# A change to a kernel

A Trainium2 kernel in raw Bass. Each change is traced through the code before it is run; then its result is given, and at the end why.

## The inputs

The reference program's inputs, by name, type and shape:

~~~text
x: float32 [16, 128, 256]
ctx_2048: float32 [16, 128, 256]
g_xattn: float32 [2]
g_ffn: float32 [2]
L0_xattn_Wq: float32 [256, 256]
L0_xattn_bq: float32 [256]
L0_xattn_Wkv: float32 [256, 512]
L0_xattn_bkv: float32 [512]
L0_xattn_Wp: float32 [256, 256]
L0_xattn_bp: float32 [256]
L0_ffn_w_norm: float32 [256]
L0_ffn_w_router: float32 [256, 32]
L0_ffn_w_gate: float32 [32, 256, 176]
L0_ffn_w_up: float32 [32, 256, 176]
L0_ffn_w_down: float32 [32, 176, 256]
L0_ffn_sw_gate: float32 [256, 704]
L0_ffn_sw_up: float32 [256, 704]
L0_ffn_sw_down: float32 [704, 256]
L0_ffn_w_shared_gate: float32 [256, 1]
L1_xattn_time_decay: float32 [256]
L1_xattn_time_first: float32 [256]
L1_ffn_gate_w: float32 [256, 8]
L1_ffn_w_gate: float32 [8, 256, 176]
L1_ffn_w_up: float32 [8, 256, 176]
L1_ffn_w_down: float32 [8, 176, 256]
L1_ffn_sw_gate: float32 [256, 352]
L1_ffn_sw_up: float32 [256, 352]
L1_ffn_sw_down: float32 [352, 256]
~~~

## The kernel

This version passes the check below. Parts that the changes do not touch are left out, as marked.

~~~python
from contextlib import ExitStack, contextmanager
import numpy as np
import concourse.bass as bass
from concourse import mybir
ALU = mybir.AluOpType
ACT = mybir.ActivationFunctionType
AX = mybir.AxisListType
F32 = mybir.dt.float32
BF16 = mybir.dt.bfloat16
F16 = mybir.dt.float16
U8 = mybir.dt.uint8
U16 = mybir.dt.uint16
U32 = mybir.dt.uint32
ds = bass.ds
P = 128
ROUND = 12582912.0
LN_EPS = 1e-5
RMS_EPS = 1e-6
FAR = float(1 << 20)
class Mark:
    def __init__(self, name, rel, loop):
        self.name, self.rel, self.loop = name, rel, loop
class Loop:
    def __init__(self, number, i, n, per, start):
        self.number, self.i, self.n, self.per, self.start, self.open = number, i, n, per, start, True
class Ledger:
    HEAD_START = 1024
    def __init__(self, nc, ctx):
        self.nc = nc
        self.engines = {"pe": nc.tensor, "dve": nc.vector, "act": nc.scalar, "pool": nc.gpsimd, "sp": nc.sync}
        self.sem = {n: ctx.enter_context(nc.semaphore(f"finished_{n}")) for n in ("pe", "dve", "act", "pool")}
        self.count = {n: self.HEAD_START for n in self.sem}
        self.loop = None
        self.loops = 0
        self.seen = {}
        for n in self.sem:
            self.engines[n].sem_inc(self.sem[n], self.HEAD_START)
    def done(self, name, instruction):
        self.count[name] += 1
        instruction.then_inc(self.sem[name], 1)
        return Mark(name, self.count[name], self.loop)
    def wait(self, waiter, marks, back=0):
# ... lines 43 to 49 left out
        for m in best.values():
# ... lines 51 to 62 left out
            else:
# ... lines 64 to 66 left out
                self.seen[key] = m.rel - back * lp.per[m.name]
            self.engines[waiter].wait_ge(self.sem[m.name], value)
    def run(self, name, after, build):
        self.wait(name, after)
        return self.done(name, build(self.engines[name]))
    @contextmanager
    def repeat(self, n, **per):
        per = {e: per.get(e, 0) for e in self.sem}
        start = dict(self.count)
        with self.nc.Fori(0, n) as i:
            self.loops += 1
            self.loop = Loop(self.loops, i, n, per, start)
            self.count = {e: 0 for e in self.sem}
            yield i
            assert self.count == per, f"counts in one iteration: {self.count}"
        self.loop.open = False
        self.loop = None
        self.count = {e: start[e] + n * per[e] for e in self.sem}
    def meet(self):
        marks = [Mark(n, self.count[n], None) for n in self.sem]
        for waiter in self.engines:
            self.wait(waiter, marks)
def program(nc, a, out, stop=None):
    x, ctx_in = a["x"], a["ctx_2048"]
    B, T, C = x.shape
    NT = B
    NTOK = NT * T
    H = 16
    HD = C // H
    CK = C // P
    NPAIR = H // 2
    KB = 64
    E0, K0, F0 = a["L0_ffn_w_gate"].shape[0], 4, a["L0_ffn_w_gate"].shape[2]
    CAP = 128
# ... lines 101 to 103 left out
    FC = F0 // 2
    G = 4
    NG = NT // G
    assert T == P and F0 == F1 and CK == 2 and NTOK == 2048
    dispatched = nc.dram_tensor("dispatched_rows", [E0 * CAP, C], F32).ap()
    answered = nc.dram_tensor("answered_rows", [E0 * CAP, C], F32).ap()
    NBLOCKS1 = -(-(NTOK * K1 // P + E1) // 8) * 8
    dispatched1 = nc.dram_tensor("dispatched_rows_1", [NBLOCKS1 * P, C], F32).ap()
    answered1 = nc.dram_tensor("answered_rows_1", [NBLOCKS1 * P, C], F32).ap()
    ZEROED = (E0 * CAP + NBLOCKS1 * P) // 512
    with ExitStack() as whole:
        led = Ledger(nc, whole)
        def sem(name):
            return whole.enter_context(nc.semaphore(name))
        def dve(after, build):
            return led.run("dve", after, build)
        def act(after, build):
            return led.run("act", after, build)
        def pool(after, build):
            return led.run("pool", after, build)
        def buffers(stack):
            return lambda name, shape, dt=F32: stack.enter_context(nc.sbuf_tensor(name, shape, dt))
        sb = buffers(whole)
        bank = whole.enter_context(nc.psum_tensor("bank", [P, 8, 512], F32))
        def flat(b0, b1):
            return bank[:, b0:b1, :].rearrange("p b n -> p (b n)")
        def matmuls(after, groups):
            led.wait("pe", after)
            for dst, terms in groups:
                for n, (lhsT, rhs) in enumerate(terms):
                    mm = nc.tensor.matmul(dst, lhsT, rhs, start=(n == 0), stop=(n == len(terms) - 1))
            return led.done("pe", mm)
        def transposes(after, pairs, ident):
            led.wait("pe", after)
            for dst, src in pairs:
                mm = nc.tensor.transpose(dst, src, ident)
            return led.done("pe", mm)
        def previous_iteration(waiter, *names):
            for n in names:
                led.wait(waiter, [Mark(n, led.loop.per[n], led.loop)], back=1)
# ... lines 144 to 164 left out
        with ExitStack() as attention:
# ... lines 166 to 173 left out
            with ExitStack() as prepare:
# ... lines 175 to 189 left out
                def fetch_tokens(g):
                    nc.sync.dma_start(x_sb[:, g * G:(g + 1) * G, :], xr[:, g * G:(g + 1) * G, :]).then_inc(s_x[g], 16)
                    nc.scalar.dma_start(ctx_sb[:, g * G:(g + 1) * G, :], cr[:, g * G:(g + 1) * G, :]).then_inc(s_ctx[g], 16)
# ... lines 193 to 212 left out
                m_z = pool([], lambda e: e.memset(zeros[:], 0.0))
                led.wait("sp", [m_z])
                for rows in [dispatched[512 * r:512 * (r + 1), :] for r in range(E0 * CAP // 512)] + \
                            [dispatched1[512 * r:512 * (r + 1), :] for r in range(NBLOCKS1 * P // 512)]:
                    nc.sync.dma_start(rows.rearrange("(p f) c -> p (f c)", p=P), zeros[:]).then_inc(s_zero, 16)
                m_eps = dve([], lambda e: e.memset(eps_ln[:], LN_EPS))
                dve([], lambda e: e.memset(eps_rms[:], RMS_EPS))
                def tile_stats(t, ready):
                    return dve(ready, lambda e: e.bn_stats(stats[:, t, :], x_sb[:, t, :]))
                def layer_stats(m, t0=0, t1=NT):
                    led.wait("dve", [m])
                    for t in range(t0, t1):
                        m = dve([], lambda e: e.bn_aggr(mv[:, t, :], stats[:, t, :]))
                    m = act([m, m_eps], lambda e: e.activation(std[:, t0:t1], mv[:, t0:t1, 1], ACT.Sqrt, bias=eps_ln[:], scale=1.0))
                    m = dve([m], lambda e: e.reciprocal(rstd[:, t0:t1], std[:, t0:t1]))
                    return dve([m], lambda e: e.scalar_tensor_tensor(nmr[:, t0:t1], mv[:, t0:t1, 0], -1.0, rstd[:, t0:t1], ALU.mult, ALU.mult))
                def first_stats(t0, t1):
                    for t in range(t0, t1):
                        if t % G == 0:
                            nc.vector.wait_ge(s_x[t // G], 16)
                        m = tile_stats(t, [])
                    return layer_stats(m, t0, t1)
# ... lines 235 to 240 left out
                M = {}
                def turned_in(src, banks, after):
                    return transposes(after, [(flat(*banks)[:, (c * G + k) * P:(c * G + k + 1) * P], src[:, k, c * P:(c + 1) * P])
                                              for c in range(CK) for k in range(G)], ident[:])
                def project(m_in, srcT, w, c0, bias, banks):
                    return matmuls(m_in, [(flat(*banks)[:, k * C:(k + 1) * C],
                                           [(ones_row[:], bias[:])] + [(srcT[:, c, k * P:(k + 1) * P], w[:, c, c0:c0 + C]) for c in range(CK)])
                                          for k in range(G)])
                def inputs(g):
                    led.wait("dve", [M.get(("turn x", g - 1)), first_stats(0, G) if g == 0 else m_stats])
                    for k in range(G):
                        t = g * G + k
                        m = dve([], lambda e: e.tensor_scalar(xn[:, k, :], x_sb[:, t, :], rstd[:, t:t + 1], nmr[:, t:t + 1], ALU.mult, ALU.add))
                    M["turn x", g] = turned_in(xn, (0, 2), [m, M.get(("v out", g - 1))])
                    M["x turned", g] = act([M["turn x", g], M.get(("q product", g - 1))],
                                           lambda e: e.copy(xnT[:].rearrange("p c n -> p (c n)"), flat(0, 2)))
                    nc.tensor.wait_ge(s_ctx[g], 16)
                    m = turned_in(ctx_sb[:, g * G:(g + 1) * G, :], (6, 8), [M.get(("k back", g - 2, 2)), M.get(("k back", g - 2, 3))])
                    M["c turned", g] = act([m], lambda e: e.copy(ctxT[:, :, g * G * P:(g + 1) * G * P], flat(6, 8).rearrange("p (c n) -> p c n", c=CK)))
                def q_products(g):
                    M["q product", g] = project([M["x turned", g], M.get(("q read", g - 1))], xnT, wq, 0, bq_row, (2, 4))
                def k_products(g):
                    cT = ctxT[:, :, g * G * P:(g + 1) * G * P]
                    M["k product", g] = project([M["c turned", g], M.get(("k read", g - 1))], cT, wkv, 0, bk_row, (4, 6))
                def v_products(g):
                    cT = ctxT[:, :, g * G * P:(g + 1) * G * P]
                    m = matmuls([], [(bank[:, c, :], [(wkv[:, k, C + c * P:C + (c + 1) * P], cT[:, k, :]) for k in range(CK)]) for c in range(CK)])
                    for c in range(CK):
                        M["v out", g] = act([m], lambda e: e.activation(vT[:, c, g * G * P:(g + 1) * G * P], bank[:, c, :], ACT.Identity,
                                                                        bias=bv[:, c:c + 1], scale=1.0))
                def value_maxima(g):
                    M["v max", g] = dve([M["v out", g]], lambda e: e.tensor_reduce(vmax[:, :, g], vT[:, :, g * G * P:(g + 1) * G * P], AX.X, ALU.max,
                                                                                   apply_absolute_value=True))
                def quantise(m_in, banks, premult, sc, rc, y):
                    src = flat(*banks).rearrange("p (t h d) -> p (t h) d", t=G, h=H)
                    m = dve([m_in], lambda e: e.tensor_reduce(rc, src, AX.X, ALU.max, apply_absolute_value=True))
                    m_s = dve([m], lambda e: e.tensor_scalar(sc, rc, premult / 127.0, 1e-8, ALU.mult, ALU.max))
                    m = dve([m_s], lambda e: e.reciprocal(rc, sc))
                    if premult != 1.0:
                        m = dve([m], lambda e: e.tensor_scalar(rc, rc, premult, None, ALU.mult))
                    m_y = dve([m], lambda e: e.tensor_tensor(y, src, rc.unsqueeze(2).broadcast_to([P, G * H, HD]), ALU.mult))
                    m = dve([m_y], lambda e: e.tensor_scalar(y, y, 127.0, -127.0, ALU.min, ALU.max))
                    return m_s, m_y, m
                def heads(buffer):
                    return buffer[:].rearrange("p t (h d) -> p (t h) d", h=H)
                def thirds(buffer, r):
                    return buffer[:, :, :, r * HD:(r + 1) * HD].rearrange("p t h d -> p (t h) d")
                def quantise_q(g):
                    sc = sq_all[:, g * G * H:(g + 1) * G * H]
                    m_s, M["q read", g], m = quantise(M["q product", g], (2, 4), 0.25, sc, small[:, 0, :], heads(y1))
                    pool([m_s], lambda e: e.tensor_scalar(nsq_all[:, g * G * H:(g + 1) * G * H], sc, -1.0, None, ALU.mult))
                    m = dve([m, M.get(("q thrice", g - 1))], lambda e: e.tensor_scalar(qint[:], y1[:], ROUND, -ROUND, ALU.add, ALU.add))
                    led.wait("act", [m, M.get(("q back", g - 1, 3))])
                    for r in range(3):
                        M["q thrice", g] = act([], lambda e: e.copy(thirds(qrep, r), heads(qint)))
                def quantise_k(g):
                    sc = small[:, 1, :]
                    _, M["k read", g], m = quantise(M["k product", g], (4, 6), 1.0, sc, small[:, 2, :], heads(y2))
                    m = dve([m], lambda e: e.tensor_scalar(y2[:], y2[:], ROUND, -ROUND, ALU.add, ALU.add))
                    m = dve([m], lambda e: e.tensor_tensor(heads(y2), heads(y2), sc.unsqueeze(2).broadcast_to([P, G * H, HD]), ALU.mult))
                    m = act([m, M.get(("k turn", g - 1, 3))], lambda e: e.copy(thirds(ksplit, 0), heads(y2)))
                    m = dve([m], lambda e: e.tensor_tensor(heads(y2), heads(y2), thirds(ksplit, 0), ALU.subtract))
                    m = act([m], lambda e: e.copy(thirds(ksplit, 1), heads(y2)))
                    M["k split", g] = dve([m], lambda e: e.tensor_tensor(thirds(ksplit, 2), heads(y2), thirds(ksplit, 1), ALU.subtract))
                def turn_back(what, g, m_in, src, put):
                    for k in range(G):
                        view = bank[:, 6 + k % 2, :].bitcast(BF16)
                        m = transposes([m_in, M.get("bank free %d" % (k % 2))],
                                       [(view[:, p * P:(p + 1) * P], src[:, k, 2 * p:2 * p + 2, :].rearrange("p h d -> p (h d)"))
                                        for p in range(NPAIR)], ident_b[:])
                        M[what + " turn", g, k] = m
                        M[what + " back", g, k] = M["bank free %d" % (k % 2)] = put(g, k, m, view.rearrange("p (a n) -> p a n", a=NPAIR))
                def put_q(g, k, m, view):
                    return act([m], lambda e: e.copy(qT_all[:, :, (g * G + k) * P:(g * G + k + 1) * P], view))
                def put_k(g, k, m, view):
                    first = g * G * P + (k // 2) * 2 * P + k % 2
                    return dve([m], lambda e: e.tensor_copy(kT[:, :, first:first + 2 * P - 1:2], view))
                inputs(0)
                m_stats = first_stats(G, NT)
# ... lines 320 to 342 left out
                sv, rv = small[:, 0, 0:CK], small[:, 1, 0:CK]
                m = dve([], lambda e: e.tensor_reduce(sv, vmax[:], AX.X, ALU.max))
                m_sv = dve([m], lambda e: e.tensor_scalar(sv, sv, 1.0 / 127.0, 1e-8, ALU.mult, ALU.max))
                m = dve([m_sv], lambda e: e.reciprocal(rv, sv))
                vint = ctx_sb[:].rearrange("p t c -> p (t c)").bitcast(BF16)[:, 0:CK * NTOK].rearrange("p (c n) -> p c n", c=CK)
                for c in range(CK):
                    mc = dve([m], lambda e: e.tensor_scalar(vT[:, c, :], vT[:, c, :], rv[:, c:c + 1], 127.0, ALU.mult, ALU.min))
                    mc = dve([mc], lambda e: e.tensor_scalar(vT[:, c, :], vT[:, c, :], -127.0, ROUND, ALU.max, ALU.add))
                    mc = dve([mc], lambda e: e.tensor_scalar(vint[:, c, :], vT[:, c, :], -ROUND, None, ALU.add))
                    for b in range(2):
                        view = bank[:, 2 * c + b, :].bitcast(BF16)
                        mt = transposes([mc], [(view[:, k * P:(k + 1) * P], vint[:, c, (8 * b + k) * P:(8 * b + k + 1) * P]) for k in range(8)], ident_b[:])
                        act([mt], lambda e: e.copy(v_sb[:, 8 * b:8 * b + 8, c * P:(c + 1) * P], view.rearrange("p (k n) -> p k n", k=8)))
                    dve([m_sv], lambda e: e.tensor_scalar(wp[:, c, :], wp[:, c, :], sv[:, c:c + 1], None, ALU.mult))
                dve([m_tanh], lambda e: e.tensor_scalar(bp_all[:], bp_all[:], tgates[:, 0:1], None, ALU.mult))
                led.meet()
            attn = sa("attn", [P, NT, C])
            weight8 = sa("weight8", [P, 3, NTOK], U8)
            turned8 = sa("turned8", [P, 3, NTOK // 256, P], U16)
            weight = sa("weight", [P, 3, NTOK // 256, P, 2], BF16)
            NBLOCK = NTOK // 512
            NHEAD = NT * H
            NBLK = NHEAD * NBLOCK
            top = sa("top", [P, NBLK])
            shift = sa("shift", [P, NHEAD])
            bias = sa("bias", [P, NHEAD])
            norm = sa("norm", [P, 2, H, 2])
            rnorm = sa("rnorm", [P, H])
            LN255 = float(np.log(255.0))
            AHEAD, BEHIND = 7, 5
            obank = bank[:, 7, 0:C]
            unit = [flat(3, 5), flat(5, 7)]
            s_blk, s_max = sem("score_blocks_for_maximum"), sem("maxima_taken")
            s_chain, s_bias = sem("bias_steps"), sem("biases_ready")
            s_unit, s_exp = sem("score_units_ready"), sem("exponentials_finished")
            s_turn = [sem(f"weights_turned_{k}") for k in range(3)]
            s_wide, s_val = sem("weights_widened"), sem("head_values_summed")
            s_out, s_ofree, s_rn = sem("tile_outputs_ready"), sem("tile_outputs_taken"), sem("normaliser_steps")
            m_bias = pool([], lambda e: e.tensor_tensor(x_sb[:], x_sb[:], bp_all[:].unsqueeze(1).broadcast_to([P, NT, C]), ALU.add))
            def half(n):
                return slice(KB * (n % 2), KB * (n % 2) + KB)
            def query(n):
                t, h = divmod(n, H)
                return qT_all[half(h), h // 2, t * P:(t + 1) * P]
            def keys(n, first):
                return kT[half(n), (n % H) // 2, first:first + 512]
            def last_reduction(block):
                return 2 * (block // 3) + (1 if block % 3 == 2 else 0)
            NRED = last_reduction(NBLK - 1) + 1
            group_of = [(0, 2), (2, 2)] + [(n, 4) for n in range(4, NHEAD, 4)]
            group_end = {last_reduction(NBLOCK * (n0 + k) - 1): (n0, k, i) for i, (n0, k) in enumerate(group_of)}
            group_index = {n: i for i, (n0, k) in enumerate(group_of) for n in range(n0, n0 + k)}
            tile_end = {last_reduction(NBLOCK * (H * (t + 1) + BEHIND + AHEAD)): t for t in range(NT)}
            def maximum_fills(pe, done, upto):
                while done < min(upto, NBLK):
                    j, k = divmod(done, 3)
                    if j > 0:
                        pe.wait_ge(s_max, 2 * j - 1 if k == 0 else 2 * j)
                    for b in range(done, min(done + (2 if k == 0 else 1), NBLK)):
                        pair, kb, parity = b // (2 * NBLOCK), b % (2 * NBLOCK) // 2, b % 2
                        n = 2 * pair + parity
                        pe.matmul(bank[:, b % 3, :], query(n), keys(n, kb * 512), start=True, stop=True).then_inc(s_blk, 1)
                        done = b + 1
                return done
            def attention_tensor(pe):
                done = maximum_fills(pe, 0, NBLOCK * AHEAD)
                for n in range(NHEAD + BEHIND):
                    for u in range(2):
                        if n < NHEAD:
                            if 2 * n + u >= 2:
                                pe.wait_ge(s_exp, 2 * n + u - 1)
                            for v in range(2):
                                mm = pe.matmul(unit[u][:, v * 512:(v + 1) * 512], query(n), keys(n, u * 1024 + v * 512), start=True, stop=True)
                            mm.then_inc(s_unit, 1)
                        done = maximum_fills(pe, done, NBLOCK * (n + AHEAD) + 2 * (u + 1))
                    m = n - BEHIND
                    if m >= 0:
                        t, h = divmod(m, H)
                        pe.wait_ge(s_wide, m + 1)
                        if h == 0 and t > 0:
                            pe.wait_ge(s_ofree, t)
                        for r in range(NT):
                            mm = pe.matmul(obank[:, h * HD:(h + 1) * HD], weight[:, m % 3, r // 2, :, r % 2], v_sb[:, r, h * HD:(h + 1) * HD],
                                           start=(r == 0), stop=(r == NT - 1))
                        mm.then_inc(s_val, 1)
                        if h == H - 1:
                            pe.wait_ge(s_val, m + 1)
                            pe.nop().then_inc(s_out, 1)
            def attention_vector(ve):
                chain = 0
                for r in range(max(max(tile_end), NRED) + 4):
                    if r < NRED:
                        first = 3 * (r // 2) + 2 * (r % 2)
                        count = min(2 if r % 2 == 0 else 1, NBLK - first)
                        ve.wait_ge(s_blk, first + count)
                        ve.tensor_reduce(top[:, first:first + count], bank[:, first % 3:first % 3 + count, :], AX.X, ALU.max).then_inc(s_max, 1)
                    if r - 1 in group_end:
                        n0, k, i = group_end[r - 1]
                        ve.wait_ge(s_max, r)
                        ve.tensor_reduce(shift[:, n0:n0 + k], top[:, NBLOCK * n0:NBLOCK * (n0 + k)].rearrange("p (a b c) -> p a c b", b=NBLOCK, c=2),
                                         AX.X, ALU.max).then_inc(s_chain, 1)
                    if r - 2 in group_end:
                        n0, k, i = group_end[r - 2]
                        ve.wait_ge(s_chain, 2 * i + 1)
                        ve.tensor_tensor(shift[:, n0:n0 + k], shift[:, n0:n0 + k], nsq_all[:, n0:n0 + k], ALU.mult).then_inc(s_chain, 1)
                    if r - 3 in group_end:
                        n0, k, i = group_end[r - 3]
                        ve.wait_ge(s_chain, 2 * i + 2)
                        ve.tensor_scalar(bias[:, n0:n0 + k], shift[:, n0:n0 + k], LN255, None, ALU.add).then_inc(s_bias, 1)
                    if r in tile_end:
                        t = tile_end[r]
                        ve.wait_ge(s_exp, 2 * H * (t + 1))
                        ve.tensor_tensor(rnorm[:], norm[:, t % 2, :, 0], norm[:, t % 2, :, 1], ALU.add).then_inc(s_rn, 1)
                    if r - 1 in tile_end:
                        ve.wait_ge(s_rn, 2 * tile_end[r - 1] + 1)
                        ve.reciprocal(rnorm[:], rnorm[:]).then_inc(s_rn, 1)
                    if r - 2 in tile_end:
                        t = tile_end[r - 2]
                        ve.wait_ge(s_rn, 2 * t + 2)
                        ve.wait_ge(s_out, t + 1)
                        ve.tensor_tensor(attn[:, t, :].rearrange("p (h d) -> p h d", h=H), obank.rearrange("p (h d) -> p h d", h=H),
                                         rnorm[:].unsqueeze(2).broadcast_to([P, H, HD]), ALU.mult).then_inc(s_ofree, 1)
            def attention_scalar(ac):
                for n in range(NHEAD):
                    t, h = divmod(n, H)
                    ac.wait_ge(s_bias, group_index[n] + 1)
                    if n >= 3:
                        ac.wait_ge(s_turn[n % 3], 16 * (n // 3))
                    if h == 0 and t >= 2:
                        ac.wait_ge(s_ofree, t - 1)
                    for u in range(2):
                        ac.wait_ge(s_unit, 2 * n + u + 1)
                        ac.activation(weight8[:, n % 3, u * 1024:(u + 1) * 1024], unit[u], ACT.Exp, bias=bias[:, n:n + 1],
                                      scale=sq_all[:, n:n + 1], accum_out=norm[:, t % 2, h, u:u + 1]).then_inc(s_exp, 1)
            def attention_sync(sp):
                for n in range(NHEAD):
                    sp.wait_ge(s_exp, 2 * n + 2)
                    if n >= 3:
                        sp.wait_ge(s_wide, n - 2)
                    sp.dma_start_transpose(turned8[:, n % 3, :, :], weight8[:, n % 3, :].bitcast(U16)).then_inc(s_turn[n % 3], 16)
            def attention_pool(po):
                for n in range(NHEAD):
                    po.wait_ge(s_turn[n % 3], 16 * (n // 3 + 1))
                    if n >= 3:
                        po.wait_ge(s_val, n - 2)
                    po.tensor_copy(weight[:, n % 3, :, :, :].rearrange("p c q two -> p (c q two)"),
                                   turned8[:, n % 3, :, :].rearrange("p c q -> p (c q)").bitcast(U8)).then_inc(s_wide, 1)
            attention_tensor(nc.tensor)
            attention_vector(nc.vector)
            attention_scalar(nc.scalar)
            attention_sync(nc.sync)
            attention_pool(nc.gpsimd)
            nc.vector.wait_ge(s_ofree, NT)
            nc.tensor.wait_ge(s_ofree, NT)
            nc.scalar.wait_ge(s_ofree, NT)
            led.meet()
            aT = sa("aT", [P, 2, CK, G * P])
            def turn_attention(g, free):
                m = transposes([free], [(flat(2 * (g % 2), 2 * (g % 2) + 2)[:, (c * G + k) * P:(c * G + k + 1) * P],
                                         attn[:, g * G + k, c * P:(c + 1) * P]) for c in range(CK) for k in range(G)], ident[:])
                return [act([m], lambda e: e.copy(aT[:, g % 2, 0, :], bank[:, 2 * (g % 2), :])),
                        dve([m], lambda e: e.tensor_copy(aT[:, g % 2, 1, :], bank[:, 2 * (g % 2) + 1, :]))]
            added = {}
            turned = {0: turn_attention(0, None)}
            for g in range(NG):
                out_banks = flat(4 + 2 * (g % 2), 6 + 2 * (g % 2))
                if g + 1 < NG:
                    turned[g + 1] = turn_attention(g + 1, product if g else None)
                product = matmuls(turned[g] + [added.get(g - 2)], [(out_banks[:, k * C:(k + 1) * C],
                                                                    [(aT[:, g % 2, c, k * P:(k + 1) * P], wp[:, c, :]) for c in range(CK)])
# ... lines 513 to 518 left out
            led.meet()
        def turn_and_route(make, rows, destT, w=None, n=0, logits=None):
            made = {g: make(g) for g in range(2)}
            read, copied = {}, {}
            for g in range(NG + 1):
                if g < NG:
                    b = 2 * (g % 2)
                    m = transposes([made[g]] + read.get(g - 2, []), [(flat(b, b + 2)[:, (c * G + k) * P:(c * G + k + 1) * P], rows[:, g * G + k, c * P:(c + 1) * P])
                                                                     for c in range(CK) for k in range(G)], ident[:])
                    read[g] = [act([m], lambda e: e.copy(destT[:, 0, g * G * P:(g + 1) * G * P], bank[:, b, :])),
                               dve([m], lambda e: e.tensor_copy(destT[:, 1, g * G * P:(g + 1) * G * P], bank[:, b + 1, :]))]
                    if g + 2 < NG:
                        made[g + 2] = make(g + 2)
                if w is not None and g > 0:
                    r = g - 1
                    m = matmuls(read[r] + [copied.get(r - 2)], [(bank[:, 4 + r % 2, k * n:(k + 1) * n],
# ... lines 535 to 537 left out
        def load(s, dst, src):
            nc.sync.dma_start(dst, src).then_inc(s, 16)
        def silu_times_up(after, rhs, gate_w, up_w, widths, hT, sil, free):
            mh = None
            for c, w in enumerate(widths):
                b = free["n"] % 2
                free["n"] += 1
                mg = matmuls(after + [free["gate", b]], [(bank[0:w, b, :], [(gate_w(c, k), rhs(k)) for k in range(CK)])])
                mu = matmuls([free["up", b]], [(bank[0:w, 2 + b, :], [(up_w(c, k), rhs(k)) for k in range(CK)])])
                ms = act([mg, free["up", b]], lambda e: e.activation(sil[0:w, b, :], bank[0:w, b, :], ACT.Silu))
                mh = dve([ms, mu, free["hidden"]], lambda e: e.tensor_tensor(hT[0:w, c, :], sil[0:w, b, :], bank[0:w, 2 + b, :], ALU.mult))
                free["gate", b], free["up", b] = ms, mh
            return mh
        def nothing_read():
            return {("gate", 0): None, ("gate", 1): None, ("up", 0): None, ("up", 1): None, "hidden": None, "n": 0}
        def top_experts(sr, logits, E, K, tag, ready):
            pr = sr(tag + "pr", [P, NT, E])
            top8, idx8 = sr(tag + "top8", [P, NT, 8]), sr(tag + "idx8", [P, NT, 8], U32)
# ... lines 556 to 575 left out
            return top8, hot, m
        def route(tag, stack, logits, E, K, ready, capacity, dest, wts, owner=None, put=None):
            s = buffers(stack)
            before, every = s(tag + "before", [P, P], BF16), s(tag + "every", [P, P], BF16)
# ... lines 580 to 640 left out
            return m_d
        def dispatch(s_done, dest, K, rows, target, m_d):
            led.wait("pool", [m_d])
            for t in range(NT):
                for k in range(K):
                    nc.gpsimd.indirect_dma_start(out=target, out_offset=bass.IndirectOffsetOnAxis(ap=dest[:, t, k:k + 1], axis=0),
                                                 in_=rows[:, t, :], in_offset=None, bounds_check=target.shape[0] - 1,
                                                 oob_is_err=False).then_inc(s_done, 16)
# ... lines 649 to 663 left out
        def expert_blocks(tag, stack, nblocks, source, target, load_weights, weights):
# ... lines 665 to 671 left out
            for s in range(STORES):
                nc.scalar.nop().then_inc(s_ey[s], 16)
            order = []
            for s in range(TURN + 2):
# ... lines 676 to 687 left out
            with led.repeat(nblocks // TURN, **count) as i:
                m = {}
                def need(waiter, *steps):
                    for step, s in steps:
                        if s >= 0:
                            led.wait(waiter, [m[step, s]])
                        else:
                            engine, rel = place[step, s + TURN]
                            led.wait(waiter, [Mark(engine, rel, led.loop)], back=1)
                def fetch(s):
                    need("sp", ("answer", s - SLOTS))
                    load(s_ew[s % SLOTS], erow[:, s % SLOTS, :], source[ds((i * TURN + s) * P, P), :])
                    return 16 * (1 + load_weights(s % SLOTS, i * TURN + s, s_ew[s % SLOTS]))
                def rows(s):
                    n = fetched.pop(s)
                    nc.tensor.wait_ge(s_ew[s % SLOTS], n)
                    nc.tensor.nop().then_inc(s_ew[s % SLOTS], -n)
                    need("pe", ("rowsT", s - 2))
                    mt = transposes([], [(bank[:, s % 2, c * P:(c + 1) * P], erow[:, s % SLOTS, c * P:(c + 1) * P]) for c in range(CK)], ident[:])
                    need("act", ("hidden", s - 2))
                    m["rowsT", s] = act([mt], lambda e: e.copy(erowT[:, s % 2, :, :].rearrange("p c n -> p (c n)"), bank[:, s % 2, 0:CK * P]))
                def hidden(s):
                    gate_up, _ = weights(s % SLOTS, i * TURN + s)
                    need("pe", ("rowsT", s), ("h", s - 2))
                    m["hidden", s] = matmuls([], [(bank[:, 2 + s % 2, 0:F2], [(erowT[:, s % 2, k, :], gate_up(k)) for k in range(CK)])])
                    need("act", ("hidden", s), ("h", s - 2))
                    m["silu", s] = act([], lambda e: e.activation(esil[:, s % 2, :], bank[:, 2 + s % 2, 0:F0], ACT.Silu))
                    need("dve", ("silu", s), ("turn", s - 2))
                    m["h", s] = dve([], lambda e: e.tensor_tensor(eh[:, s % 2, :], esil[:, s % 2, :], bank[:, 2 + s % 2, F0:F2], ALU.mult))
                def turn(s):
                    need("pe", ("h", s), ("hT", s - 2))
                    m["turn", s] = transposes([], [(bank[0:FC, 4 + s % 2, c * P:(c + 1) * P], eh[:, s % 2, c * FC:(c + 1) * FC]) for c in range(2)], ident[:])
                    need("dve", ("turn", s), ("answer", s - 2))
                    m["hT", s] = dve([], lambda e: e.tensor_copy(ehT[:, s % 2, :, :].rearrange("p c n -> p (c n)"), bank[0:FC, 4 + s % 2, 0:2 * P]))
                def answer(s):
                    _, down = weights(s % SLOTS, i * TURN + s)
                    need("pe", ("hT", s), ("y", s - 2))
                    m["answer", s] = matmuls([], [(bank[:, 6 + s % 2, 0:C], [(ehT[:, s % 2, c, :], down(c)) for c in range(2)])])
                    nc.scalar.wait_ge(s_ey[s % STORES], 16)
                    nc.scalar.nop().then_inc(s_ey[s % STORES], -16)
                    m["y", s] = act([m["answer", s]], lambda e: e.copy(yrow[:, s % STORES, :], bank[:, 6 + s % 2, 0:C]))
                    led.wait("act", [m["y", s]])
                    nc.scalar.dma_start(target[ds((i * TURN + s) * P, P), :], yrow[:, s % STORES, :]).then_inc(s_ey[s % STORES], 16)
# ... lines 731 to 736 left out
        def combine(tag, stack, K, source, dest, wts, acc, tgate, shared, store=None):
# ... lines 738 to 740 left out
            for t in range(NT):
                for k in range(K):
                    nc.gpsimd.indirect_dma_start(out=got[:, t, k, :], out_offset=None, in_=source,
                                                 in_offset=bass.IndirectOffsetOnAxis(ap=dest[:, t, k:k + 1], axis=0),
                                                 bounds_check=source.shape[0] - 1, oob_is_err=False).then_inc(s_got[t], 16)
            def add(first, after=()):
                m = {}
                led.wait("dve", after)
# ... lines 749 to 771 left out
        with ExitStack() as ffn:
# ... lines 773 to 781 left out
            def shared0(i, before_acc=(), between=None):
                return shared_block(i, xT, lambda c, k: swg[:, k, c * P:(c + 1) * P], lambda c, k: swu[:, k, c * P:(c + 1) * P],
                                    lambda c: swd[:, c, :], WID0, hT, sil, acc, sgate, list(before_acc), between)
            with ExitStack() as routing:
# ... lines 786 to 797 left out
                m = [pool([], lambda e: e.memset(swg[:, :, FS0:], 0.0)), pool([], lambda e: e.memset(swu[:, :, FS0:], 0.0)),
                     pool([], lambda e: e.memset(swd[:, NW0 - 1, :], 0.0))]
                led.wait("sp", m)
                load(s_wf, swg[:, :, 0:FS0], a["L0_ffn_sw_gate"].rearrange("(c p) n -> p c n", p=P))
                load(s_wf, swu[:, :, 0:FS0], a["L0_ffn_sw_up"].rearrange("(c p) n -> p c n", p=P))
# ... lines 803 to 814 left out
                def scaled(g):
                    for t in range(g * G, (g + 1) * G):
                        m = dve([], lambda e: e.scalar_tensor_tensor(rows0[:, t, :], acc[:, t, :], rinv[:, t:t + 1], wn[:], ALU.mult, ALU.mult))
                    return m
# ... lines 819 to 839 left out
                def load_expert(s, e, signal):
                    load(signal, wgu[:, s, :, 0, :], a["L0_ffn_w_gate"][e].rearrange("(c p) n -> p c n", p=P))
                    load(signal, wgu[:, s, :, 1, :], a["L0_ffn_w_up"][e].rearrange("(c p) n -> p c n", p=P))
                    load(signal, wdn[:, s, :, :], a["L0_ffn_w_down"][e].rearrange("(c p) n -> p c n", p=FC))
                    return 3
# ... lines 845 to 847 left out
            with ExitStack() as combining:
                last_stats = combine("c0_", combining, K0, answered, dest, wts, acc, tgates[:, 2:3], shared0)
                led.meet()
        def normalised(rows, m_stats):
            led.wait("dve", [m_stats])
            def make(g):
                for t in range(g * G, (g + 1) * G):
                    m = dve([], lambda e: e.tensor_scalar(rows[:, t, :], x_sb[:, t, :], rstd[:, t:t + 1], nmr[:, t:t + 1], ALU.mult, ALU.add))
                return m
            return make
# ... lines 858 to 919 left out
        s_out = sem("output_stored")
        WID1 = [P] * (FS1 // P) + ([FS1 % P] if FS1 % P else [])
        with ExitStack() as ffn1:
# ... lines 923 to 932 left out
            def shared1(i, before_acc=(), between=None):
                return shared_block(i, xT1, lambda c, k: v1g[:, k, c * P:c * P + WID1[c]], lambda c, k: v1u[:, k, c * P:c * P + WID1[c]],
                                    lambda c: v1d[0:WID1[c], c, :], WID1, hT1, sil1, acc1, None, list(before_acc), between)
            with ExitStack() as routing1:
# ... lines 937 to 944 left out
                for e in range(E1):
                    load(s_w1, w1gu[:, e, :, 0:F1], a["L1_ffn_w_gate"][e].rearrange("(c p) n -> p c n", p=P))
                    load(s_w1, w1gu[:, e, :, F1:], a["L1_ffn_w_up"][e].rearrange("(c p) n -> p c n", p=P))
                    load(s_w1, w1d[:, e, :, :], a["L1_ffn_w_down"][e].rearrange("(c p) n -> p c n", p=FC))
                nc.tensor.wait_ge(s_v1, 16 * (3 + len(WID1)))
                m_stats = layer_stats(last_stats)
                turn_and_route(normalised(rows1, m_stats), rows1, xT1, w1r, E1, logits1)
# ... lines 952 to 962 left out
            with ExitStack() as experts1:
                nc.tensor.wait_ge(s_w1, 16 * 3 * E1)
                expert_of = {}
                def weights1(s, block):
                    if s not in expert_of or expert_of[s][0] is not led.loop or expert_of[s][2] == 2:
                        expert_of[s] = [led.loop, nc.tensor.value_load(owner[0:1, ds(block, 1)], min_val=0, max_val=E1 - 1), 0]
                    expert_of[s][2] += 1
                    r = expert_of[s][1]
                    return lambda k: w1gu[:, r, k, :], lambda c: w1d[:, r, c, :]
                expert_blocks("x1_", experts1, NBLOCKS1, dispatched1, answered1, lambda s, block, signal: 0, weights1)
                led.meet()
                def store(t, m):
                    led.wait("sp", [m])
                    nc.sync.dma_start(outr[:, t:t + G, :], x_sb[:, t:t + G, :]).then_inc(s_out, 16)
                combine("c1_", experts1, K1, answered1, dest1, wts1, acc1, tgates[:, 3:4], shared1, store)
                nc.sync.wait_ge(s_out, 16 * NG)
                led.meet()
def kernel(**inputs):
# ... lines 981 to 985 left out
    for name, value in inputs.items():
        arrays[f"in_{name}"] = _np.ascontiguousarray(value)
        args[name] = nc.dram_tensor(f"in_{name}", arrays[f"in_{name}"].shape, mybir.dt.from_np(arrays[f"in_{name}"].dtype),
                                    kind="ExternalInput").ap()
    result = nc.dram_tensor("result", inputs["x"].shape, F32, kind="ExternalOutput").ap()
# ... lines 991 to 993 left out
~~~

## The check

Each version is built for the chip and then run in the instruction-level simulator with its race detector on. The run must end, and the outputs must be finite and agree with the reference within bounds. A version can fail by a data race, a semaphore race, a deadlock, NaN or inf, wrong values, a read of memory that it has not written, or a refusal by the build. The simulator fills memory that was never written with NaN and refuses most reads of bytes that still belong to an earlier tile. The race detector takes semaphore waits and drains, with what follows from them, as order. Queue order serves between TensorE's matmuls and transposes, except in the row-tile case below; on another engine it does not order a compute instruction's write after an earlier compute instruction's read, whatever the distance. It also counts as data races, when nothing orders them, two engines on one PSUM bank and 32-partition quadrant, reads included; two matmuls from different row tiles of one tiling mode into one bank and quadrant; and two Pool instructions in which different Q7 cores both read or both write the same 16 partitions, the cores being counted from each operand's start partition. A wait on an engine's compute instruction covers its earlier compute instructions. Most reads of SBUF or PSUM bytes last written under another tensor's name are refused, padding included.

## Change 1, to the kernel above

~~~diff
--- before.py
+++ after.py
@@ -360,108 +360,110 @@
             weight8 = sa("weight8", [P, 3, NTOK], U8)
             turned8 = sa("turned8", [P, 3, NTOK // 256, P], U16)
             weight = sa("weight", [P, 3, NTOK // 256, P, 2], BF16)
+            query2 = sa("query2", [P, 2, H, P], BF16)
             NBLOCK = NTOK // 512
             NHEAD = NT * H
             NBLK = NHEAD * NBLOCK
+            NUNIT = 2 * NHEAD
             top = sa("top", [P, NBLK])
             shift = sa("shift", [P, NHEAD])
             bias = sa("bias", [P, NHEAD])
             norm = sa("norm", [P, 2, H, 2])
-            rnorm = sa("rnorm", [P, H])
+            rnorm = sa("rnorm", [P, 2, H])
             LN255 = float(np.log(255.0))
-            AHEAD, BEHIND = 7, 5
-            obank = bank[:, 7, 0:C]
+            LEAD, BEHIND = 7 * NBLOCK, 5
             unit = [flat(3, 5), flat(5, 7)]
             s_blk, s_max = sem("score_blocks_for_maximum"), sem("maxima_taken")
-            s_chain, s_bias = sem("bias_steps"), sem("biases_ready")
+            s_shift, s_scaled, s_bias = sem("group_maxima_joined"), sem("shifts_scaled"), sem("biases_ready")
             s_unit, s_exp = sem("score_units_ready"), sem("exponentials_finished")
             s_turn = [sem(f"weights_turned_{k}") for k in range(3)]
             s_wide, s_val = sem("weights_widened"), sem("head_values_summed")
-            s_out, s_ofree, s_rn = sem("tile_outputs_ready"), sem("tile_outputs_taken"), sem("normaliser_steps")
+            s_ofree, s_rn, s_rnv = sem("tile_outputs_taken"), sem("normalisers_added"), sem("normalisers_inverted")
+            s_qz, s_q2 = sem("padded_queries_zeroed"), [sem(f"padded_queries_copied_{k}") for k in range(2)]
             m_bias = pool([], lambda e: e.tensor_tensor(x_sb[:], x_sb[:], bp_all[:].unsqueeze(1).broadcast_to([P, NT, C]), ALU.add))
             def half(n):
                 return slice(KB * (n % 2), KB * (n % 2) + KB)
-            def query(n):
-                t, h = divmod(n, H)
-                return qT_all[half(h), h // 2, t * P:(t + 1) * P]
-            def keys(n, first):
-                return kT[half(n), (n % H) // 2, first:first + 512]
             def last_reduction(block):
                 return 2 * (block // 3) + (1 if block % 3 == 2 else 0)
             NRED = last_reduction(NBLK - 1) + 1
             group_of = [(0, 2), (2, 2)] + [(n, 4) for n in range(4, NHEAD, 4)]
-            group_end = {last_reduction(NBLOCK * (n0 + k) - 1): (n0, k, i) for i, (n0, k) in enumerate(group_of)}
+            group_end = {last_reduction(NBLOCK * (n0 + k) - 1): (n0, k) for n0, k in group_of}
             group_index = {n: i for i, (n0, k) in enumerate(group_of) for n in range(n0, n0 + k)}
-            tile_end = {last_reduction(NBLOCK * (H * (t + 1) + BEHIND + AHEAD)): t for t in range(NT)}
-            def maximum_fills(pe, done, upto):
-                while done < min(upto, NBLK):
-                    j, k = divmod(done, 3)
+            tile_end = {last_reduction(NBLOCK * (H * (t + 1) + BEHIND + 2) + LEAD): t for t in range(NT)}
+            def fill_maxima(pe, block, count):
+                for b in range(block, min(block + count, NBLK)):
+                    j, k = divmod(b, 3)
                     if j > 0:
-                        pe.wait_ge(s_max, 2 * j - 1 if k == 0 else 2 * j)
-                    for b in range(done, min(done + (2 if k == 0 else 1), NBLK)):
-                        pair, kb, parity = b // (2 * NBLOCK), b % (2 * NBLOCK) // 2, b % 2
-                        n = 2 * pair + parity
-                        pe.matmul(bank[:, b % 3, :], query(n), keys(n, kb * 512), start=True, stop=True).then_inc(s_blk, 1)
-                        done = b + 1
-                return done
+                        pe.wait_ge(s_max, 2 * j - 1 if k < 2 else 2 * j)
+                    pair, kb, parity = b // (2 * NBLOCK), b % (2 * NBLOCK) // 2, b % 2
+                    n = 2 * pair + parity
+                    t, h = divmod(n, H)
+                    pe.matmul(bank[:, b % 3, :], qT_all[half(h), h // 2, t * P:(t + 1) * P], kT[half(h), h // 2, kb * 512:(kb + 1) * 512],
+                              start=True, stop=True).then_inc(s_blk, 1)
+                return min(block + count, NBLK)
+            def fill_unit(pe, u):
+                if u >= NUNIT:
+                    return u
+                n, first = u // 2, u % 2 * 1024
+                t, h = divmod(n, H)
+                if u % (2 * H) == 0:
+                    pe.wait_ge(s_q2[t % 2], 32 * (t // 2 + 1))
+                if u >= 2:
+                    pe.wait_ge(s_exp, u - 1)
+                for v in range(2):
+                    mm = pe.matmul(unit[u % 2][:, v * 512:(v + 1) * 512], query2[:, t % 2, h, :],
+                                   kT[:, h // 2, first + v * 512:first + (v + 1) * 512], start=True, stop=True)
+                mm.then_inc(s_unit, 1)
+                return u + 1
+            def sum_values(pe, step, count, u):
+                ready = NT * (u // 2 - BEHIND if u < NUNIT else NHEAD)
+                for step in range(step, max(step, min(step + count, ready))):
+                    m, r = divmod(step, NT)
+                    t, h = divmod(m, H)
+                    if r == 0:
+                        pe.wait_ge(s_wide, m + 1)
+                        if h == 0 and t > 1:
+                            pe.wait_ge(s_ofree, t - 1)
+                    o = bank[:, 7, t % 2 * C + h * HD:t % 2 * C + (h + 1) * HD]
+                    mm = pe.matmul(o, weight[:, m % 3, r // 2, :, r % 2], v_sb[:, r, h * HD:(h + 1) * HD], start=(r == 0), stop=(r == NT - 1))
+                    if r == NT - 1:
+                        mm.then_inc(s_val, 1)
+                    step += 1
+                return step
             def attention_tensor(pe):
-                done = maximum_fills(pe, 0, NBLOCK * AHEAD)
-                for n in range(NHEAD + BEHIND):
-                    for u in range(2):
-                        if n < NHEAD:
-                            if 2 * n + u >= 2:
-                                pe.wait_ge(s_exp, 2 * n + u - 1)
-                            for v in range(2):
-                                mm = pe.matmul(unit[u][:, v * 512:(v + 1) * 512], query(n), keys(n, u * 1024 + v * 512), start=True, stop=True)
-                            mm.then_inc(s_unit, 1)
-                        done = maximum_fills(pe, done, NBLOCK * (n + AHEAD) + 2 * (u + 1))
-                    m = n - BEHIND
-                    if m >= 0:
-                        t, h = divmod(m, H)
-                        pe.wait_ge(s_wide, m + 1)
-                        if h == 0 and t > 0:
-                            pe.wait_ge(s_ofree, t)
-                        for r in range(NT):
-                            mm = pe.matmul(obank[:, h * HD:(h + 1) * HD], weight[:, m % 3, r // 2, :, r % 2], v_sb[:, r, h * HD:(h + 1) * HD],
-                                           start=(r == 0), stop=(r == NT - 1))
-                        mm.then_inc(s_val, 1)
-                        if h == H - 1:
-                            pe.wait_ge(s_val, m + 1)
-                            pe.nop().then_inc(s_out, 1)
+                block, u, step = fill_maxima(pe, 0, LEAD), 0, 0
+                while block < NBLK or u < NUNIT or step < NT * NHEAD:
+                    block = fill_maxima(pe, block, 2)
+                    u = fill_unit(pe, u)
+                    block = fill_maxima(pe, block, 1)
+                    step = sum_values(pe, step, 8, u)
+                    block = fill_maxima(pe, block, 2)
+                    u = fill_unit(pe, u)
+                    block = fill_maxima(pe, block, 1)
+                    step = sum_values(pe, step, 8, u)
+                    u = fill_unit(pe, u)
+                    step = sum_values(pe, step, 8, u)
             def attention_vector(ve):
-                chain = 0
-                for r in range(max(max(tile_end), NRED) + 4):
+                for r in range(max(max(tile_end), NRED) + 1):
                     if r < NRED:
                         first = 3 * (r // 2) + 2 * (r % 2)
                         count = min(2 if r % 2 == 0 else 1, NBLK - first)
                         ve.wait_ge(s_blk, first + count)
                         ve.tensor_reduce(top[:, first:first + count], bank[:, first % 3:first % 3 + count, :], AX.X, ALU.max).then_inc(s_max, 1)
                     if r - 1 in group_end:
-                        n0, k, i = group_end[r - 1]
+                        n0, k = group_end[r - 1]
                         ve.wait_ge(s_max, r)
                         ve.tensor_reduce(shift[:, n0:n0 + k], top[:, NBLOCK * n0:NBLOCK * (n0 + k)].rearrange("p (a b c) -> p a c b", b=NBLOCK, c=2),
-                                         AX.X, ALU.max).then_inc(s_chain, 1)
-                    if r - 2 in group_end:
-                        n0, k, i = group_end[r - 2]
-                        ve.wait_ge(s_chain, 2 * i + 1)
-                        ve.tensor_tensor(shift[:, n0:n0 + k], shift[:, n0:n0 + k], nsq_all[:, n0:n0 + k], ALU.mult).then_inc(s_chain, 1)
-                    if r - 3 in group_end:
-                        n0, k, i = group_end[r - 3]
-                        ve.wait_ge(s_chain, 2 * i + 2)
-                        ve.tensor_scalar(bias[:, n0:n0 + k], shift[:, n0:n0 + k], LN255, None, ALU.add).then_inc(s_bias, 1)
+                                         AX.X, ALU.max).then_inc(s_shift, 1)
                     if r in tile_end:
                         t = tile_end[r]
-                        ve.wait_ge(s_exp, 2 * H * (t + 1))
-                        ve.tensor_tensor(rnorm[:], norm[:, t % 2, :, 0], norm[:, t % 2, :, 1], ALU.add).then_inc(s_rn, 1)
-                    if r - 1 in tile_end:
-                        ve.wait_ge(s_rn, 2 * tile_end[r - 1] + 1)
-                        ve.reciprocal(rnorm[:], rnorm[:]).then_inc(s_rn, 1)
-                    if r - 2 in tile_end:
-                        t = tile_end[r - 2]
-                        ve.wait_ge(s_rn, 2 * t + 2)
-                        ve.wait_ge(s_out, t + 1)
-                        ve.tensor_tensor(attn[:, t, :].rearrange("p (h d) -> p h d", h=H), obank.rearrange("p (h d) -> p h d", h=H),
-                                         rnorm[:].unsqueeze(2).broadcast_to([P, H, HD]), ALU.mult).then_inc(s_ofree, 1)
+                        ve.wait_ge(s_rn, t + 1)
+                        ve.reciprocal(rnorm[:, t % 2, :], rnorm[:, t % 2, :]).then_inc(s_rnv, 1)
+                        ve.wait_ge(s_rnv, t + 1)
+                        ve.wait_ge(s_val, H * (t + 1))
+                        ve.tensor_tensor(attn[:, t, :].rearrange("p (h d) -> p h d", h=H),
+                                         bank[:, 7, t % 2 * C:(t % 2 + 1) * C].rearrange("p (h d) -> p h d", h=H),
+                                         rnorm[:, t % 2, :].unsqueeze(2).broadcast_to([P, H, HD]), ALU.mult).then_inc(s_ofree, 1)
             def attention_scalar(ac):
                 for n in range(NHEAD):
                     t, h = divmod(n, H)
@@ -469,24 +471,52 @@
                     if n >= 3:
                         ac.wait_ge(s_turn[n % 3], 16 * (n // 3))
                     if h == 0 and t >= 2:
-                        ac.wait_ge(s_ofree, t - 1)
+                        ac.wait_ge(s_rn, t - 1)
                     for u in range(2):
                         ac.wait_ge(s_unit, 2 * n + u + 1)
                         ac.activation(weight8[:, n % 3, u * 1024:(u + 1) * 1024], unit[u], ACT.Exp, bias=bias[:, n:n + 1],
                                       scale=sq_all[:, n:n + 1], accum_out=norm[:, t % 2, h, u:u + 1]).then_inc(s_exp, 1)
+            def pad_queries(sp, t):
+                for parity in range(2):
+                    rows = slice(KB * parity, KB * parity + KB)
+                    sp.dma_start(query2[rows, t % 2, parity:H:2, :], qT_all[rows, :, t * P:(t + 1) * P]).then_inc(s_q2[t % 2], 16)
             def attention_sync(sp):
+                sp.wait_ge(s_qz, 1)
+                pad_queries(sp, 0)
                 for n in range(NHEAD):
+                    t, h = divmod(n, H)
+                    if h == 1 and t + 1 < NT:
+                        sp.wait_ge(s_exp, 2 * H * t)
+                        pad_queries(sp, t + 1)
                     sp.wait_ge(s_exp, 2 * n + 2)
                     if n >= 3:
                         sp.wait_ge(s_wide, n - 2)
                     sp.dma_start_transpose(turned8[:, n % 3, :, :], weight8[:, n % 3, :].bitcast(U16)).then_inc(s_turn[n % 3], 16)
+            def make_biases(po, i):
+                n0, k = group_of[i]
+                sh = shift[:, n0:n0 + k]
+                po.wait_ge(s_shift, i + 1)
+                po.tensor_tensor(sh, sh, nsq_all[:, n0:n0 + k], ALU.mult).then_inc(s_scaled, 1)
+                po.wait_ge(s_scaled, i + 1)
+                po.tensor_scalar(bias[:, n0:n0 + k], sh, LN255, None, ALU.add).then_inc(s_bias, 1)
             def attention_pool(po):
+                po.memset(query2[:], 0.0).then_inc(s_qz, 1)
+                for i in range(3):
+                    make_biases(po, i)
                 for n in range(NHEAD):
+                    if n % 4 == 1 and n // 4 + 3 < len(group_of):
+                        make_biases(po, n // 4 + 3)
                     po.wait_ge(s_turn[n % 3], 16 * (n // 3 + 1))
                     if n >= 3:
                         po.wait_ge(s_val, n - 2)
                     po.tensor_copy(weight[:, n % 3, :, :, :].rearrange("p c q two -> p (c q two)"),
                                    turned8[:, n % 3, :, :].rearrange("p c q -> p (c q)").bitcast(U8)).then_inc(s_wide, 1)
+                    t, h = divmod(n, H)
+                    if h == H - 1:
+                        if t >= 2:
+                            po.wait_ge(s_ofree, t - 1)
+                        po.wait_ge(s_exp, 2 * (n + 1))
+                        po.tensor_tensor(rnorm[:, t % 2, :], norm[:, t % 2, :, 0], norm[:, t % 2, :, 1], ALU.add).then_inc(s_rn, 1)
             attention_tensor(nc.tensor)
             attention_vector(nc.vector)
             attention_scalar(nc.scalar)
~~~

### Trace

1. Diff in order.
   - New `query2` [P,2,H,P] BF16, 8192 bytes per partition; `rnorm` gains two slots; `obank` goes, `LEAD` is 28 blocks.
   - Semaphores `s_chain` and `s_out` go; `s_shift`, `s_scaled`, `s_rnv`, `s_qz`, `s_q2[2]` come.
   - `fill_maxima` fills banks 0-2 block by block; `tile_end` moves.
   - `fill_unit` multiplies K=128 padded queries into banks 3-6.
   - `sum_values` writes bank 7 in halves chosen by `t % 2`.
   - The PE loop interleaves 6 blocks, 3 units and 24 value steps.
   - Vector keeps maxima, shifts, reciprocal and the final scaling; Pool takes the biases and the normaliser sum.
   - Scalar waits on `s_rn` instead of `s_ofree`; sync copies the padded queries.

2. `query2`. Pool runs `memset(query2[:])`, and sync waits `s_qz` >= 1 before `pad_queries(sp, 0)`. Each DMA covers 64 partitions x 8 heads x 128 on both sides. Even heads fill rows 0-63, odd heads rows 64-127, and the other half stays zero, so K=128 against `kT[:, h // 2]` gives the right scores. Each tile adds 2 x 16 to its semaphore, and PE waits 32*(t//2+1): 32 for t=0 and 1, 64 for t=2. Does the refill for t+1 overwrite slot (t-1)%2 too early? Sync waits `s_exp` >= 32t, which follows every unit of tile t-1. That closes it, and no two tiles' increments on one semaphore are in flight past an unfinished wait.

3. `fill_maxima`. Block 3 (j=1, k=0) waits `s_max` >= 1, block 4 also 1, block 5 waits 2. Reduction 0 reads banks 0-1 and reduction 1 reads bank 2, so each bank is free before its refill. Blocks b and b+3 use different row halves in one bank, but the `s_max` wait lies between them.

4. Biases. Vector writes `shift`, Pool waits `s_shift` >= i+1, multiplies, waits `s_scaled`, and writes `bias` with `s_bias`. All operands are in SBUF, so Pool may touch them. Groups 0-2 come first; at n=1 group 3 (heads 8-11) is made. Can Pool stall the ring? At n=4q+1 it needs about 16q+50 blocks. PE meets the `s_wide` wait of head 4q+1 at u = 8q+14, after about 16q+55 blocks, and Scalar can run through head 4q+6 without it. No cycle there.

5. Normalisers. Pool adds `norm` after head 16t+15 behind `s_exp` >= 32(t+1), and for t >= 2 behind `s_ofree` >= t-1, so slot t%2 of `rnorm` has been read. Scalar reuses a `norm` slot behind `s_rn` >= t-1. Vector waits `s_rn`, then `s_rnv`. Each SBUF hazard has an edge.

6. Can vector stall on `s_val` at a tile end? For t=0, `tile_end` uses block 4*(16+7)+28 = 120, whose reduction is r=80, covering blocks 120 and 121. PE iteration 15 starts with block=118 and u=45. `sum_values` starts at u=12 and then does 8 steps per unit, so after u steps = 8*(u-11). At u=46 that is 280, past the 256 that tile 0 needs. `s_val` >= 16 is met without vector advancing. The final iterations drain, since `ready` becomes 4096 at u=512 and vector's loop runs through the last tile end. No deadlock.

7. Bank 7. The removed code had one region and `if h == 0 and t > 0: pe.wait_ge(s_ofree, t)`, so PE touched bank 7 for a tile only after vector had read the previous tile. The new lines are:
   `if h == 0 and t > 1: pe.wait_ge(s_ofree, t - 1)`
   `o = bank[:, 7, t % 2 * C + h * HD:...]`
   Tile 0 uses columns 0-255 and tile 1 columns 256-511 of the same 2 KiB bank, on all partitions. The bytes are disjoint, the bank and quadrants are not. The Trainium skill's PSUM page says that a TensorE write and a VectorE read in one bank and quadrant collide even at disjoint columns, and that guarding must be by bank x quadrant.

8. Does some other edge keep tile 1's matmuls away from vector's read of tile 0? Vector at r=80 waits `s_blk` >= 122, then `s_rn` >= 1, `s_rnv` >= 1, `s_val` >= 16, and reads `bank[:, 7, 0:256]`. PE in iteration 15:
   - blocks 118, 119; unit 45; block 120; sums to step 280
   - blocks 121, 122; unit 46; block 123; sums 280-287
   - unit 47; sums 288-295
   - iteration 16: block 124, then block 125.

   Sums before block 121 precede the read through `s_blk`. Steps 280-295 (heads 17 and 18, tile 1) come after block 121. Their gates are: block 122 needs `s_max` >= 80, block 123 needs 81, and reduction r=80 supplies the 81st before vector's bank 7 read. Block 125 needs 82, the first value implying that read, and it comes after step 295.

9. Other gates before steps 280-295: `s_exp` >= 45 and 46 are heads 22-23, and Scalar has no `s_ofree` wait and only an `s_rn` wait from t=2. `s_wide` >= 19 comes from Pool, whose `s_ofree` wait starts at t=2. `s_q2` for tile 1 waits only on exponentials. None follows `s_ofree` = 1. PE writes at steps 280-295 are therefore unordered against vector's read in bank 7, same quadrants. The pattern repeats at later tile ends, because head 0 of tile t waits only for tile t-2.

10. Remaining places. `weight` slots still wait `s_val` and `s_wide`. Units wait `s_exp` >= u-1, so banks 3-4 and 5-6 stay guarded. The closing waits on `s_ofree` >= NT remain. The total SBUF space cannot be formed from the printed lines; 8 KiB beside buffers guessed at roughly 140 KiB gives no ground for a refusal.

11. Weighing. Padding, biases, slots and progress all close. The bank 7 overlap of step 9 is missing an edge on every schedule, and it is met at the first tile end, before any value could reach the output. The forecast is a PSUM bank conflict between TensorE value sums of tile 1 and VectorE's read of tile 0, reported as a data race.

Verdict before the run: it fails with a data race (chance of passing: 5 in 100).

### Result

The version failed with a data race.

~~~text
PsumBankConflict: PSUM bank conflict (core 0): DVE READ(bank) and the earlier PE WRITE(bank) both use PSUM bank 7, partitions 0-31, and nothing orders them: the earlier instruction is PE instruction #980 and engine DVE is only synchronized with PE instructions through #958.
Prior Instruction I-1730 :  PE Matmult out=[dt.float32@bank_set+3872:[[4096, 128], [1, 16]]] in=[dt.bfloat16@v_sb_set+1824:[[4096, 128], [1, 16]], dt.bfloat16@weight_set+769:[[6144, 128], [2, 128]]] start_tensor_calc=False stop_tensor_calc=False tile_size=(128, 128) tile_position=(0, 0) 
Current Instruction I-9170 : DVE TensorTensor wait:S[head_values_summed]>=16 out=[dt.float32@attn_set:[[4096, 128], [1, 256]]] in=[dt.float32@bank_set+3584:[[4096, 128], [1, 256]], dt.float32@rnorm_set:[[32, 128], [1, 16], [0, 16]]] op=AluOpType.mult  update:S[tile_outputs_taken]++1
~~~

## Trying a fix

Steps 8 and 9 found it. PE #980 writes bank 7 at 3872 - 3584 = column 288, head 18; I-9170 reads tile 0 behind `s_val` >= 16, ordered only through #958. PE must await `s_ofree` >= t, and `tile_end` must precede that wait's block supply.

~~~diff
--- before.py
+++ after.py
@@ -390,5 +390,5 @@
             group_end = {last_reduction(NBLOCK * (n0 + k) - 1): (n0, k) for n0, k in group_of}
             group_index = {n: i for i, (n0, k) in enumerate(group_of) for n in range(n0, n0 + k)}
-            tile_end = {last_reduction(NBLOCK * (H * (t + 1) + BEHIND + 2) + LEAD): t for t in range(NT)}
+            tile_end = {last_reduction(NBLOCK * (H * (t + 1) + BEHIND) + LEAD): t for t in range(NT)}
             def fill_maxima(pe, block, count):
                 for b in range(block, min(block + count, NBLK)):
@@ -423,6 +423,6 @@
                     if r == 0:
                         pe.wait_ge(s_wide, m + 1)
-                        if h == 0 and t > 1:
-                            pe.wait_ge(s_ofree, t - 1)
+                        if h == 0 and t > 0:
+                            pe.wait_ge(s_ofree, t)
                     o = bank[:, 7, t % 2 * C + h * HD:t % 2 * C + (h + 1) * HD]
                     mm = pe.matmul(o, weight[:, m % 3, r // 2, :, r % 2], v_sb[:, r, h * HD:(h + 1) * HD], start=(r == 0), stop=(r == NT - 1))
~~~

Every bank 7 write of a tile now follows the previous tile's read. The risk is deadlock. Tile 0's read moves to r=74, needing 113 blocks; PE has filled 118 before step 256. Finishing step 255 needs block 114, gated by `s_max` >= 75, which r=74 supplies before the read. For later tiles the supply is at least 64(t+1)+52 blocks against at most 64(t+1)+50 needed. A hidden later fault remains possible. Chance of passing: 88 in 100.

The patched version passed the check.

The pass confirms that the added `s_ofree` wait orders the bank 7 accesses and that the kernel ends; the patched version was not run on a chip. It cures the fault but gives up overlapping a tile's scaling with the next tile's sums, so the `t % 2 * C` halves serve no purpose. Neither hunk was tested alone. "For later tiles the supply is at least 64(t+1)+52" is false for t=15: there are 1024 blocks, and its read comes after all reductions.

## Why change 1 failed

The deciding rule, from the Trainium skill's PSUM page, is that a bank and quadrant count, not the columns. Before the change, `if h == 0 and t > 0: pe.wait_ge(s_ofree, t)` held these sums back.

A chip would be harmed whenever the accesses coincide: the PSUM page reports `PSUM_COLLISION`, status 1004 and wrong read data even at disjoint columns. This kernel on a chip is not run.

The trace in hindsight. The forecast was right. Steps 7 to 9 decided it: the disjoint halves of one bank, the PE order after block 121, and the absence of any gate implying `s_ofree` = 1. The message agrees with step 8: PE reached the end of the sums that step listed as unordered.

Step 9 is false in "`s_exp` >= 45 and 46 are heads 22-23": the 45th and 46th exponentials are units 44 and 45, both head 22. The conclusion stands.

Step 10's "roughly 140 KiB" was a guess at space; the build produced a program, which settles that doubt. The failing run does not test the progress argument of step 6 beyond the first tile end. The patched version ran to the end, but with an earlier `tile_end` and a stronger wait. By the count, the restored wait alone would deadlock: PE would stop at step 256 after 118 blocks, while the old `tile_end` needs 122. That version was not run.

To carry over. When a PSUM accumulator is double-buffered by columns inside one bank and its reuse wait is relaxed by a tile, check that the other engine's read is still ordered against writes to the other half, because the hazard goes by bank and quadrant. When that wait is put back, check that the reader can reach its read with the work issued before the wait.
